# A change to a kernel

A Trainium2 kernel in raw Bass. Each change is traced through the code before it is run; then its result is given, and at the end why.

## The inputs

From the reference program:

~~~python
kernel_name = 'mk_early_fusion_d1_tok_img1024_r4_4797b3'
~~~

The reference program's inputs, by name, type and shape:

~~~text
x: float32 [16, 3, 96, 96]
txt: float32 [16, 128, 256]
L0_tok_W_lin: float32 [256, 768]
L0_tok_b_lin: float32 [256]
L0_tok_class_token: float32 [1, 1, 256]
L0_tok_position_embeddings: float32 [1, 37, 256]
L0_attn_Wq: float32 [256, 256]
L0_attn_Wk: float32 [256, 64]
L0_attn_Wv: float32 [256, 64]
L0_attn_Wo: float32 [256, 256]
L0_ffn_w1: float32 [1024, 256]
L0_ffn_conv_w: float32 [1024, 1, 3]
L0_ffn_conv_b: float32 [1024]
L0_ffn_w2: float32 [256, 1024]
~~~

## The kernel

This version passes the check below. Parts that the changes do not touch are left out, as marked.

~~~python
import numpy as np
from contextlib import ExitStack
import concourse.bass as bass
from concourse import mybir
F32 = mybir.dt.float32
BF16 = mybir.dt.bfloat16
F32R = mybir.dt.float32r
U16 = mybir.dt.uint16
I8 = mybir.dt.int8
ALU = mybir.AluOpType
ACT = mybir.ActivationFunctionType
AX = mybir.AxisListType
B = 16
CH, IMG, PATCH = 3, 96, 16
GRID = IMG // PATCH
NPATCH = GRID * GRID
TXT = 128
SEQ = 1 + NPATCH + TXT
D = 256
# ... lines 20 to 22 left out
HID = 1024
# ... lines 24 to 28 left out
PAIRS = B // 2
T = 2 * SEQ
NT = 3
TT = T // NT
KD = D // 128
MH = HID // 128
QB = 30
NB = T // QB
QP = REP * QB
KW = QB + 2 * HALF_WINDOW
SLOTS = 4
GROUPS = [range(g, min(g + SLOTS, NB)) for g in range(0, NB, SLOTS)]
NG = len(GROUPS)
VS = 2 * HD
HALFC = MH // 2
QK = HKV * HD
QC = REP * QK
# ... lines 46 to 48 left out
LOADS = 4
PER_LOAD = B // LOADS
LROWS = PER_LOAD * CH * GRID
KP = CH * PATCH * PATCH // 128
NTOK = B * NPATCH
# ... lines 54 to 60 left out
def tok_pieces(s):
    out = []
    for b in range(B):
        lo, hi = max(NPATCH * b, TOK_AT[s]), min(NPATCH * (b + 1), TOK_AT[s + 1])
        if lo < hi:
            t, row = ((0, 1), (1, SEQ - TT + 1))[b % 2]
            out.append((lo - TOK_AT[s], hi - lo, b // 2, t, row + lo - NPATCH * b))
    return out
def tok_tiles(n):
    return [s for s in range(TOKT) if any(p[2] == n for p in tok_pieces(s))]
C_ID = 0
C_REST = 128
C_ROPE = C_REST
C_KVM = C_ROPE + NT * 2 * HD
C_MAGIC = C_KVM + HKV
C_HOT = C_MAGIC + 1
# ... lines 77 to 149 stand in the diff
    for kv in range(HKV):
        for part in range(2):
            c[QK * part + HD * kv:QK * part + HD * (kv + 1), C_KVM + kv] = 1.0
    c[:, C_MAGIC] = MAGIC
    at = np.arange(C_END - C_HOT)
    c[at % NPATCH, C_HOT + at] = 1.0
    c[NPATCH, C_HOT:C_END] = 1.0
    inv = (1.0 / 10000.0 ** (np.arange(0, HD, 2, dtype=np.float32) / np.float32(HD))).astype(np.float32)
    pos = (np.arange(T) % SEQ).astype(np.float32)
# ... lines 159 to 165 left out
    masks = np.zeros((NB, QB, KW), np.float32)
    for j in range(NB):
# ... lines 168 to 170 left out
    masks = np.repeat(masks, REP, axis=1).transpose(1, 0, 2).reshape(QP, NB * KW)
    bits = (np.ascontiguousarray(masks).view(np.uint32) >> 16).astype(np.uint16)
    return c, bits
def build(nc, x, txt, ident_d, lin_d, pos_d, cls_d, consts, wqk_d, maskbits, wo_d, conv_d, w1, w2, out):
    with ExitStack() as ctx:
# ... lines 176 to 196 left out
        mask_sb = sb("mask_sb", [QP, NB * KW], U16)
        mask_v = mask_sb[:, :].bitcast(BF16).rearrange("p (j k) -> p j k", j=NB)
# ... lines 199 to 202 left out
        wqk = sb("wqk", [128, KD, QKC + QK])
        wo_sb = sb("wo_sb", [128, 2, D])
        conv = sb("conv", [128, MH, 4])
        cw, cb = conv[:, :, 0:3], conv[:, :, 3]
        w1T = sb("w1T", [128, KD, HID])
        w2T = sb("w2T", [128, MH, D], BF16)
# ... lines 209 to 213 left out
        raw, at = carve(shared, 0, LROWS, [LOADS, PATCH * IMG])
        srt, at = carve(shared, at, LROWS, [2, GRID, PATCH * PATCH])
        u, at = carve(shared, 0, 128, [MH, T])
        th, at = carve(shared, at, 128, [HALFC, T])
        gm, at = carve(shared, at, 128, [3, T])
        g8, at = carve(shared, at, 128, [MH, T], I8)
        gq, at = carve(shared, at, 128, [MH, T], BF16)
        xn2, at = carve(shared, at, TT, [NT, D])
        diag, at = carve(shared, at, TT, [T])
        wn = sb("wn", [128, MH * D + 2 * HID])
        pixT, at = carve(wn, 0, 128, [KP, NTOK])
        w1n, at = carve(wn, 0, 128, [MH, D])
        w2n, at = carve(wn, at, 128, [2, HID])
        w1q = sb("w1q", [128, MH, D], BF16)
# ... lines 228 to 232 left out
        h = sb("h", [TT, PAIRS, NT, D])
        st1 = sb("st1", [TT, NT, 6])
        mv1 = sb("mv1", [TT, NT, 2])
        ve1 = sb("ve1", [TT, NT])
        rs1 = sb("rs1", [TT, NT])
        xn = sb("xn", [TT, NT, D])
        xnT = sb("xnT", [128, KD, T])
# ... lines 240 to 246 left out
        vw = [sb(f"vw{i}", [KW, NB, VS, HKV]) for i in range(2)]
# ... lines 248 to 256 left out
        ve2 = sb("ve2", [TT, NT])
        rs2 = sb("rs2", [TT, NT])
        am1 = sb("am1", [TT, 4, NT])
        xT_hi = sb("xT_hi", [128, KD, T])
        xT_lo = sb("xT_lo", [128, KD, T])
# ... lines 262 to 271 left out
        def xs_bank(n, k):
            return (Z_BANKS if n < PAIRS - 1 else (F_BANK, N_BANK))[k]
        def up_bank(n, m):
            return Z_BANKS[m % 2] if n < PAIRS - 1 else (*S_BANKS, PT_BANK, C_BANK)[m % 4]
        def down_bank(n, t):
            return Z_BANKS[t % 2] if n < PAIRS - 1 else (*Z_BANKS, S_BANKS[0])[t]
        def k_bank(n, part):
            return F_BANK if n else (C_BANK, N_BANK)[part]
# ... lines 280 to 294 left out
        stats1, aggr1, var1, rstd1, xn_made = (sem(s) for s in ("stats1", "aggr1", "var1", "rstd1", "xn_made"))
        xn_turned, xn_kept = sem("xn_turned"), sem("xn_kept")
# ... lines 297 to 305 left out
        stats2, aggr2, var2, rstd2, xn2_made = (sem(s) for s in ("stats2", "aggr2", "var2", "rstd2", "xn2_made"))
        max1, clip1, scale1, undo1, x_rounded, xs_made = (sem(s) for s in (
            "max1", "clip1", "scale1", "undo1", "x_rounded", "xs_made"))
        xs_turned, x_high, x_low = sem("xs_turned"), sem("x_high"), sem("x_low")
        up_done, mid_tap, left_tap, conv_done, tanhed, silued = (sem(s) for s in (
            "up_done", "mid_tap", "left_tap", "conv_done", "tanhed", "silued"))
        part_maxed, g_maxed, max_turned, max2, clip2, scale2, undo2, diag_made = (sem(s) for s in (
            "part_maxed", "g_maxed", "max_turned", "max2", "clip2", "scale2", "undo2", "diag_made"))
# ... lines 314 to 347 left out
        def _(sp):
            xv = x.rearrange("b c (hp py) w -> (b c hp) (py w)", py=PATCH)
            def load_img(i):
                sp.dma_start(raw[:, i, :], xv[LROWS * i:LROWS * (i + 1), :]).then_inc(img_in[i], 16)
            load_img(0)
            sp.dma_start(wlT[:, :, :], lin_d).then_inc(wlin_in, 16)
            for p0, p1, t, b, r0 in TXT_PARTS:
                sp.dma_start(h[p0:p1, 0, t, :], txt_v[b, r0:r0 + p1 - p0, 0, :]).then_inc(txt_first, 16)
            for i in range(1, LOADS):
                load_img(i)
            def move_tokens(s):
                sp.wait_ge(tok_kept, s + 1)
                for r, cnt, n, t, row in tok_pieces(s):
                    sp.dma_start(h[row:row + cnt, n, t, :], tokp[r:r + cnt, s % 2, :]).then_inc(tok_in[s], 16)
            def load_w12():
                sp.wait_ge(tok_summed, TOKT)
                sp.dma_start(w1n[:, :, :], w1.rearrange("(m p) d -> p m d", p=128)).then_inc(w12_in, 16)
                sp.dma_start(w2n[:, :, :], w2.rearrange("(t p) h -> p t h", p=128)).then_inc(w12_in, 16)
            sp.wait_ge(cls_made, 1)
            sp.dma_start(h[first2:first2 + 1, :, 1, :], h[0:1, :, 0, :]).then_inc(cls_moved, 16)
            move_tokens(0)
            for p0, p1, t, b, r0 in TXT_PARTS:
                sp.dma_start(h[p0:p1, 1:PAIRS, t, :], txt_v[b, r0:r0 + p1 - p0, 1:PAIRS, :]).then_inc(txt_rest, 16)
            def load_v(n):
                sp.wait_ge(v_ones, 1)
                if n >= 2:
                    sp.wait_ge(ctx_done, NB * (n - 1))
                for t in range(NT):
                    sp.wait_ge(qk_kept, NT * n + t + 1)
                    for j in [j for j, tile in V_PARTS if tile == t]:
                        a, b = max(key_start(j), TT * t), min(key_start(j) + KW, TT * (t + 1))
                        sp.dma_start(vw[n % 2][a - key_start(j):b - key_start(j), j, 0:HD, :].rearrange("p h v -> p (h v)"),
                                     qk[a - TT * t:b - TT * t, t, QKC:]).then_inc(v_in[n % 2], 16)
# ... lines 381 to 394 stand in the diff
        def _(pool):
            nc.gpsimd.memset(half_neg[:, :], -0.5).then_inc(zeroed, 1)
            nc.gpsimd.memset(vw[0][:, :, :, :], 0.0)
            nc.gpsimd.memset(vw[1][:, :, :, :], 0.0).then_inc(zeroed, 1)
            pool.wait_ge(zeroed, 2)
            nc.gpsimd.memset(vw[0][:, :, HD, :], 1.0)
            nc.gpsimd.memset(vw[1][:, :, HD, :], 1.0)
            nc.gpsimd.memset(ones[:, :], 1.0).then_inc(v_ones, 1)
            pool.wait_ge(cls_in, 16)
# ... lines 404 to 419 stand in the diff
                o.then_inc(xn_made, 1)
            def rope(n, t):
                heads = HQ + HKV
                pool.wait_ge(qk_kept, NT * n + t + 1)
                if t:
                    pool.wait_ge(q_split[t - 1], n + 1)
                elif n > 1:
                    pool.wait_ge(q_split[NT - 1], n)
                elif n:
                    pool.wait_ge(q_split[0], 1)
                q_v = qk[:, t, 0:QKC].rearrange("p (h d) -> p h d", h=heads)
                nc.gpsimd.tensor_tensor(rc[:, :].rearrange("p (h d) -> p h d", h=heads), q_v,
                                        rope_tab[:, t, 0, :].unsqueeze(1).to_broadcast([TT, heads, HD]), ALU.mult)
                nc.gpsimd.tensor_tensor(rsn[:, :].rearrange("p (h d) -> p h d", h=heads), q_v,
                                        rope_tab[:, t, 1, :].unsqueeze(1).to_broadcast([TT, heads, HD]),
                                        ALU.mult).then_inc(rope_parts[t], 1)
                pool.wait_ge(rope_parts[t], n + 1)
                for e in range(2):
                    o = nc.gpsimd.tensor_tensor(qkr[:, e::2], rc[:, e::2], rsn[:, 1 - e::2], ALU.add)
                o.then_inc(roped[t], 1)
                pool.wait_ge(roped[t], n + 1)
                if n:
                    pool.wait_ge(q_turned if t < NT - 1 else k_turned, NT * n if t < NT - 1 else 2 * n)
                    if t < NT - 1:
                        pool.wait_ge(k_turned, 2 * n)
                r_v = qkr[:, :].rearrange("p (g c) -> p g c", c=QK)
                s_v = qsp[:, t, 0:2 * QKC].rearrange("p (g a c) -> p g a c", a=2, c=QK)
                nc.gpsimd.tensor_scalar(s_v[:, :, 0, :].bitcast(F32R), r_v, 1.0, 1.0, ALU.mult, ALU.mult)
                nc.gpsimd.tensor_scalar(qsp[:, t, 2 * QKC:].bitcast(F32R), qkr[:, QC:], 1.0, 1.0,
                                        ALU.mult, ALU.mult).then_inc(q_high[t], 1)
                pool.wait_ge(q_high[t], n + 1)
# ... lines 451 to 459 stand in the diff
                for t in range(NT):
                    o = nc.gpsimd.tensor_scalar(xn2[:, t, :], h[:, n, t, :], mv2[:, t, 0:1], rs2[:, t:t + 1],
                                                ALU.subtract, ALU.mult)
                o.then_inc(xn2_made, 1)
            def dequant_x(n):
                pool.wait_ge(undo1, n + 1)
                pool.wait_ge(x_rounded, n + 1)
                for t in range(NT):
# ... lines 468 to 484 stand in the diff
            act.dma_start(posb[:, :], pos_d).then_inc(pos_in, 16)
            act.dma_start(clsb[:, :, :], cls_d).then_inc(cls_in, 16)
            act.dma_start(cst[:, C_REST:C_END], consts).then_inc(consts_in, 16)
            act.dma_start(wqk[:, :, :], wqk_d).then_inc(wqk_in, 16)
            def sort_pix_act(i):
                act.wait_ge(img_in[i], 16)
                if i >= 2:
                    act.wait_ge(pix_turned, 2 * (i - 1))
                nc.scalar.copy(*sort_pix(i, GRID // 2, GRID)).then_inc(sorted_a, 1)
# ... lines 494 to 498 left out
            def keep_patch(s):
# ... lines 500 to 509 left out
            keep_patch(0)
            def keep_xn(n, k):
                act.wait_ge(xn_turned, KD * n + k + 1)
# ... lines 513 to 515 left out
            def keep_qk(n, t):
# ... lines 517 to 521 left out
            def keep_q(n, t):
                act.wait_ge(q_turned, NT * n + t + 1)
                if n >= 2:
                    act.wait_ge(scored, NB * (n - 1))
                nc.scalar.copy(q_hl[n % 2][:, t * TT:(t + 1) * TT, :].bitcast(F32R),
                               q_bank(n, t)[:, 0:REP * TT].rearrange("p (r c) -> p c r", r=REP)).then_inc(q_kept, 1)
            def keep_k(n, part):
                act.wait_ge(k_turned, 2 * n + part + 1)
                if n >= 2:
                    act.wait_ge(scored, NB * (n - 1))
                for kv in range(HKV):
                    o = nc.scalar.activation(kbd[n % 2][:, part, kv, :].bitcast(F32R), k_bank(n, part)[:, 0:T], ACT.Copy,
                                             scale=kvmask[:, kv:kv + 1])
                o.then_inc(k_kept, 1)
            def exp(n, j):
                g = NB * n + j
# ... lines 538 to 542 left out
            def keep_p(n, j):
                g = NB * n + j
# ... lines 545 to 548 left out
            def keep_ctx(n, k):
                js = GROUPS[k]
                act.wait_ge(ctx_done, NB * n + js[-1] + 1)
                if n or k:
                    act.wait_ge(ctx_turned, NG * n + k)
                nc.scalar.copy(ctxT[:, 0:len(js) * QP], C_BANK[:, 0:len(js) * QP]).then_inc(ctx_kept, 1)
            def keep_sel(n, k):
                js = GROUPS[k]
# ... lines 557 to 559 left out
                nc.scalar.copy(ctxP[:, :, js[0] * QB:(js[-1] + 1) * QB],
                               N_BANK[:, 0:len(js) * QP // 2].rearrange("p (q c) -> p c q", c=2)).then_inc(sel_kept, 1)
            def quant_x(n):
                act.wait_ge(scale1, n + 1)
                for t in range(NT):
                    o = nc.scalar.activation(xn2[:, t, :], xn2[:, t, :], ACT.Identity, bias=magic[0:TT, :],
                                             scale=am1[:, 2, t:t + 1])
                o.then_inc(x_rounded, 1)
            def high_x(n):
                act.wait_ge(xs_turned, n + 1)
                if n:
                    act.wait_ge(up_done, MH * n)
                for k in range(KD):
                    o = nc.scalar.copy(xT_hi[:, k, :].bitcast(F32R), xs_bank(n, k)[:, 0:T])
                o.then_inc(x_high, 1)
            def mid(n, m):
                act.wait_ge(up_done, MH * n + m + 1)
# ... lines 577 to 580 left out
            def tanh(n, p):
                ms = slice(HALFC * p, HALFC * (p + 1))
                act.wait_ge(conv_done, MH * n + HALFC * (p + 1))
# ... lines 584 to 586 left out
            def conv_g(n, p):
                ms = slice(HALFC * p, HALFC * (p + 1))
                act.wait_ge(g_scaled, NP * n + p + 1)
                if n:
                    act.wait_ge(down_done, NT * n)
                nc.scalar.copy(gq[:, ms, :], g8[:, ms, :]).then_inc(g_kept, 1)
            def keep_ternary(s):
                act.wait_ge(w_turned, s + 1)
                src = Z_BANKS[s % 2][:, :].bitcast(BF16)
                if s < 2:
                    nc.scalar.copy(w1T[:, s, :].bitcast(F32R), src).then_inc(w_kept, 1)
# ... lines 598 to 639 stand in the diff
            link_count = [0]
            def link(o):
                link_count[0] += 1
                o.then_inc(setup_chain, 1)
                dve.wait_ge(setup_chain, link_count[0])
            dve.wait_ge(ident_in, 16)
            nc.vector.tensor_copy(identb[:, :], ident).then_inc(identb_made, 1)
            nc.vector.tensor_scalar(neg_id[:, :].bitcast(F32R), ident[0:QP, 0:QP], -1.0, None,
                                    ALU.mult).then_inc(neg_made, 1)
# ... lines 649 to 660 left out
            def abs_w(n):
# ... lines 662 to 665 left out
            def ternary(n, part):
                w, tern = ((w1n, w1q), (w2n, w2q))[n]
                if n == 0 and part == 0:
# ... lines 669 to 674 left out
                if part == 0:
                    link(nc.vector.tensor_scalar(w[:, :, :], w[:, :, :], wstat[:, 2 + n:3 + n], MAGIC, ALU.mult, ALU.add))
                elif part == 1:
# ... lines 678 to 680 left out
            def stats1_of(n):
                wait_inputs(dve, n)
                if n:
                    dve.wait_ge(xn_made, n)
                for t in range(NT):
                    o = nc.vector.bn_stats(st1[:, t, :], h[:, n, t, :])
                o.then_inc(stats1, 1)
                dve.wait_ge(stats1, n + 1)
                for t in range(NT):
                    o = nc.vector.bn_aggr(mv1[:, t, :], st1[:, t, :])
# ... lines 691 to 700 stand in the diff
                heads = HQ + HKV
                rot, swap, both = pr[0:TT, 0, 0:QKC], pr[0:TT, 1, 0:QKC], pr[0:TT, 2, 0:QKC]
                dve.wait_ge(qk_kept, t + 1)
                if t == 2:
                    dve.wait_ge(q_split[1], 1)
                q_v = qk[:, t, 0:QKC].rearrange("p (h d) -> p h d", h=heads)
                nc.vector.tensor_tensor(rot.rearrange("p (h d) -> p h d", h=heads), q_v,
                                        rope_tab[:, t, 0, :].unsqueeze(1).to_broadcast([TT, heads, HD]), ALU.mult)
                nc.vector.tensor_tensor(swap.rearrange("p (h d) -> p h d", h=heads), q_v,
                                        rope_tab[:, t, 1, :].unsqueeze(1).to_broadcast([TT, heads, HD]),
                                        ALU.mult).then_inc(rope_parts[t], 1)
                dve.wait_ge(rope_parts[t], 1)
                for e in range(2):
                    o = nc.vector.tensor_tensor(both[:, e::2], rot[:, e::2], swap[:, 1 - e::2], ALU.add)
                o.then_inc(roped[t], 1)
                dve.wait_ge(roped[t], 1)
                r_v = both.rearrange("p (g c) -> p g c", c=QK)
                s_v = qsp[:, t, 0:2 * QKC].rearrange("p (g a c) -> p g a c", a=2, c=QK)
                nc.vector.tensor_copy(s_v[:, :, 0, :].bitcast(F32R), r_v)
                nc.vector.tensor_copy(qsp[:, t, 2 * QKC:].bitcast(F32R), both[:, QC:]).then_inc(q_high[t], 1)
                dve.wait_ge(q_high[t], 1)
                nc.vector.tensor_tensor(s_v[:, :, 1, :].bitcast(F32R), r_v, s_v[:, :, 0, :],
                                        ALU.subtract).then_inc(q_split[t], 1)
            def keep_k_first():
                dve.wait_ge(k_turned, 2)
                for kv in range(HKV):
                    o = nc.vector.tensor_scalar(kbd[0][:, 1, kv, :].bitcast(F32R), k_bank(0, 1)[:, 0:T],
                                                kvmask[:, kv:kv + 1], None, ALU.mult)
                o.then_inc(k_kept, 1)
            def max_s(n, j):
                g = NB * n + j
# ... lines 732 to 737 left out
            def norm(n, k):
                cnt = len(GROUPS[k])
# ... lines 740 to 746 left out
            def add_att(n, t):
                dve.wait_ge(wo_done, NT * n + t + 1)
                nc.vector.tensor_tensor(h[:, n, t, :], N_BANK[0:TT, 0:D], h[:, n, t, :], ALU.add).then_inc(h1_made, 1)
                dve.wait_ge(h1_made, NT * n + t + 1)
                nc.vector.bn_stats(st2[:, t, :], h[:, n, t, :]).then_inc(stats2, 1)
            def var_2(n):
                dve.wait_ge(stats2, NT * (n + 1))
                if n:
                    dve.wait_ge(xn2_made, n)
                for t in range(NT):
                    o = nc.vector.bn_aggr(mv2[:, t, :], st2[:, t, :])
# ... lines 758 to 773 stand in the diff
                o.then_inc(x_rounded, 1)
                dve.wait_ge(x_rounded, n + 1)
                for t in range(NT):
                    o = nc.vector.tensor_scalar(xn2[:, t, :], xn2[:, t, :], MAGIC, am1[:, 3, t:t + 1],
                                                ALU.subtract, ALU.mult)
                o.then_inc(xs_made, 1)
            def max_x(n):
                dve.wait_ge(xn2_made, n + 1)
# ... lines 782 to 791 left out
            def low_x(n):
                dve.wait_ge(x_high, n + 1)
                if n:
                    dve.wait_ge(up_done, MH * n)
                for k in range(KD):
# ... lines 797 to 799 left out
            def taps(n, m):
                z_v = up_bank(n, m)[:, 0:T].rearrange("p (b s) -> p b s", b=2)
                u_v = u[:, m, :].rearrange("p (b s) -> p b s", b=2)
                dve.wait_ge(mid_tap, MH * n + m + 1)
                nc.vector.scalar_tensor_tensor(out=u_v[:, :, 1:SEQ], in0=z_v[:, :, 0:S1], scalar=cw[:, m, 0:1],
                                               in1=u_v[:, :, 1:SEQ], op0=ALU.mult, op1=ALU.add).then_inc(left_tap, 1)
                dve.wait_ge(left_tap, MH * n + m + 1)
                nc.vector.scalar_tensor_tensor(out=u_v[:, :, 0:S1], in0=z_v[:, :, 1:SEQ], scalar=cw[:, m, 2:3],
                                               in1=u_v[:, :, 0:S1], op0=ALU.mult, op1=ALU.add).then_inc(conv_done, 1)
            def silu(n, p):
# ... lines 810 to 813 left out
            def max_g(n, p):
# ... lines 815 to 823 left out
            def scale_2(n):
# ... lines 825 to 832 left out
                nc.vector.reciprocal(am2[:, 2, :], am2[:, 1, :]).then_inc(scale2, 1)
                nc.vector.tensor_scalar(am2[:, 3, :], am2[:, 1, :], w2s[0:TT, 0:1], None, ALU.mult).then_inc(undo2, 1)
                dve.wait_ge(scale2, n + 1)
# ... lines 836 to 841 left out
            def quant_g(n, p):
                ms = slice(HALFC * p, HALFC * (p + 1))
                dve.wait_ge(scale_spread, n + 1)
                if n:
                    dve.wait_ge(g_kept, NP * (n - 1) + p + 1)
                nc.vector.tensor_tensor(g8[:, ms, :], u[:, ms, :],
                                        xs_bank(n, 1)[:, 0:T].unsqueeze(1).to_broadcast([128, HALFC, T]),
                                        ALU.mult).then_inc(g_scaled, 1)
            def add_ffn(n, t):
                dve.wait_ge(down_done, NT * n + t + 1)
                if t == 0:
# ... lines 853 to 904 stand in the diff
            pe.wait_ge(ident_in, 16)
            def turn_pix(i):
                pe.wait_ge(sorted_v, i + 1)
                pe.wait_ge(sorted_a, i + 1)
                if i:
                    pe.wait_ge(pix_kept_a, i)
                    pe.wait_ge(pix_kept_v, i)
                for half in range(2):
# ... lines 913 to 916 left out
            def patch(s):
# ... lines 918 to 926 left out
                shift = C_HOT + lo % NPATCH
                nc.tensor.matmul(dst, cst[0:POSR, shift:shift + hi - lo], posb[:, :],
                                 start=False, stop=True).then_inc(tok_summed, 1)
            turn_pix(0)
# ... lines 931 to 940 left out
            def turn_ternary(s):
# ... lines 942 to 947 left out
                for m in range(MH):
# ... lines 949 to 951 left out
            def turn_xn(n, k):
                if k == 0:
                    pe.wait_ge(xn_made, n + 1)
                    if n:
                        pe.wait_ge(k_kept, 2 * n)
                elif n:
                    pe.wait_ge(xn_kept, KD * n + k)
                for t in range(NT):
                    o = nc.tensor.transpose(xn_bank(n, k)[:, t * TT:(t + 1) * TT], xn[:, t, k * 128:(k + 1) * 128],
                                            ident[0:TT, 0:TT])
                o.then_inc(xn_turned, 1)
            def project(n, t):
                if t == 0:
                    pe.wait_ge(xn_kept, KD * (n + 1))
                elif n:
                    pe.wait_ge(qk_kept, NT * n + t)
                for k in range(KD):
                    o = nc.tensor.matmul(qk_bank(n, t)[0:TT, 0:QKC + QK], xnT[:, k, t * TT:(t + 1) * TT], wqk[:, k, :],
                                         start=(k == 0), stop=(k == KD - 1))
                o.then_inc(qk_done, 1)
            def turn_q(n, t):
# ... lines 973 to 983 left out
            def turn_k(n, part):
                if n == 0:
                    for t in range(NT):
                        pe.wait_ge(q_split[t], 1)
                    if part:
                        pe.wait_ge(q_kept, 1)
                elif part == 0:
                    pe.wait_ge(q_kept, NT * (n + 1))
                else:
                    pe.wait_ge(k_kept, 2 * n + part)
                at = 2 * QC + QK * part
                for t in range(NT):
                    o = nc.tensor.transpose(k_bank(n, part)[:, t * TT:(t + 1) * TT], qsp[:, t, at:at + 2 * QK], ident[0:TT, 0:TT])
                o.then_inc(k_turned, 1)
            def scores(n, j):
                g = NB * n + j
# ... lines 1000 to 1013 left out
                for part in range(2):
                    o = nc.tensor.matmul(dst, q_hl[n % 2][:, j * QB:(j + 1) * QB, :].bitcast(F32R),
                                         kbd[n % 2][:, part, :, k0:k0 + KW].bitcast(F32R), start=False, stop=(part == 1))
                o.then_inc(scored, 1)
            def shift(n, j):
                g = NB * n + j
# ... lines 1020 to 1023 left out
            def turn_p(n, j):
                g = NB * n + j
# ... lines 1026 to 1032 left out
            def context(n, j):
                g = NB * n + j
# ... lines 1035 to 1045 left out
            def turn_ctx(n, k):
# ... lines 1047 to 1049 left out
                for c in range(len(GROUPS[k])):
                    o = nc.tensor.transpose(N_BANK[0:QP, c * 128:(c + 1) * 128], ctxT[:, c * QP:(c + 1) * QP], ident)
                o.then_inc(ctx_turned, 1)
            def select(n, k):
                pe.wait_ge(ctx_normed, NG * n + k + 1)
                half = QP // 2
                for c in range(len(GROUPS[k])):
# ... lines 1057 to 1060 left out
            def out_proj(n, t):
# ... lines 1062 to 1068 left out
            def turn_xs(n):
# ... lines 1070 to 1073 left out
                elif n < PAIRS - 1:
                    pe.wait_ge(ffn_added, NT * n)
                for k in range(KD):
# ... lines 1077 to 1079 left out
                o.then_inc(xs_turned, 1)
            def up(n, m):
                banks_free = 2 if n < PAIRS - 1 else 4
                if m < banks_free:
                    pe.wait_ge(x_low, n + 1)
                else:
                    pe.wait_ge(conv_done, MH * n + m - banks_free + 1)
                dst = up_bank(n, m)[:, 0:T]
                for k in range(KD):
                    w = w1T[:, k, m * 128:(m + 1) * 128].bitcast(F32R)
                    nc.tensor.matmul(dst, w, xT_hi[:, k, :].bitcast(F32R), start=(k == 0), stop=False)
                    o = nc.tensor.matmul(dst, w, xT_lo[:, k, :].bitcast(F32R), start=False, stop=(k == KD - 1))
                o.then_inc(up_done, 1)
            def turn_max(n):
# ... lines 1094 to 1097 left out
            def spread(n):
                pe.wait_ge(diag_made, n + 1)
                nc.tensor.matmul(xs_bank(n, 1)[:, 0:T], ones[0:TT, :], diag, start=True, stop=True).then_inc(scale_spread, 1)
            def down(n, t):
                pe.wait_ge(g_kept, NP * (n + 1))
                if n == PAIRS - 1:
                    pe.wait_ge(ffn_added, NT * n)
                elif t == 2:
                    pe.wait_ge(ffn_added, NT * n + 1)
                for m in range(MH):
# ... lines 1108 to 1153 stand in the diff
    import concourse.bacc as _bacc
    from concourse import mybir as _mybir
    from concourse.bass_utils import run_bass_kernel_spmd as _run
    nc = _bacc.Bacc("TRN2", target_bir_lowering=False, num_devices=1)
    table, masks = constants()
    wq = inputs["L0_attn_Wq"].reshape(KD, 128, HKV, REP, HD).transpose(1, 0, 3, 2, 4).reshape(128, KD, QC)
    wk = inputs["L0_attn_Wk"].reshape(KD, 128, QK).transpose(1, 0, 2)
    wv = inputs["L0_attn_Wv"].reshape(KD, 128, HKV, HD).transpose(1, 0, 3, 2).reshape(128, KD, QK)
    pos = inputs["L0_tok_position_embeddings"].reshape(POSR, D)
    conv_w, conv_b = inputs["L0_ffn_conv_w"].reshape(HID, 3), inputs["L0_ffn_conv_b"].reshape(HID, 1)
    laid_out = {
# ... lines 1165 to 1174 left out
        "conv": _np.concatenate([conv_w, conv_b], axis=1).reshape(MH, 128, 4).transpose(1, 0, 2),
# ... lines 1176 to 1179 left out
    for name, a in laid_out.items():
        a = _np.ascontiguousarray(a)
        arrays[f"in_{name}"] = a
        args.append(nc.dram_tensor(f"in_{name}", a.shape, _mybir.dt.from_np(a.dtype), kind="ExternalInput").ap())
# ... lines 1184 to 1187 left out
~~~

## The check

Each version is built for the chip and then run in the instruction-level simulator with its race detector on. The run must end, and the outputs must be finite and agree with the reference within bounds. A version can fail by a data race, a semaphore race, a deadlock, NaN or inf, wrong values, a read of memory that it has not written, or a refusal by the build. The simulator fills memory that was never written with NaN and refuses most reads of bytes that still belong to an earlier tile. The race detector takes semaphore waits and drains, with what follows from them, as order. Queue order serves between TensorE's matmuls and transposes, except in the row-tile case below; on another engine it does not order a compute instruction's write after an earlier compute instruction's read, whatever the distance. It also counts as data races, when nothing orders them, two engines on one PSUM bank and 32-partition quadrant, reads included; two matmuls from different row tiles of one tiling mode into one bank and quadrant; and two Pool instructions in which different Q7 cores both read or both write the same 16 partitions, the cores being counted from each operand's start partition. A wait on an engine's compute instruction covers its earlier compute instructions. Most reads of SBUF or PSUM bytes last written under another tensor's name are refused, padding included.

## Change 1, to the kernel above

~~~diff
--- before.py
+++ after.py
@@ -77,73 +77,93 @@
 C_END = C_HOT + 128 + NPATCH
 V_PARTS = [(j, t) for j in range(NB) for t in range(NT)
            if key_start(j) < TT * (t + 1) and key_start(j) + KW > TT * t]
-Q = 4
+Q = 32
 STEP = Q * NB
 NP = 2
-TURN_XN = (-43, -41)
-PROJECT = (-39, -35, -31)
-TURN_Q = (-27, -19, -11)
-TURN_K = (-7, -3)
-SCORES = tuple(Q * j for j in range(NB))
-SHIFT = tuple(Q * j + 4 for j in range(NB))
-TURN_P = tuple(Q * j + 6 for j in range(NB))
-CONTEXT = tuple(Q * j + 8 for j in range(NB))
-CTX_END = [CONTEXT[js[-1]] for js in GROUPS]
-TURN_CTX = tuple(q + 3 for q in CTX_END)
-SELECT = tuple(q + 7 for q in CTX_END)
-OUT_PROJ = tuple(q + 11 for q in CTX_END)
-TURN_XS = (74,)
-UP = tuple(80 + 2 * m for m in range(MH))
-TURN_MAX = (104,)
-SPREAD = (106,)
-DOWN = (112, 114, 116)
-KEEP_XN = (-42, -40)
-KEEP_QK = (-38, -34, -30)
-KEEP_Q = (-26, -18, -10)
-KEEP_K = (-6, -2)
-EXP = tuple(Q * j + 4 for j in range(NB))
-KEEP_P = tuple(Q * j + 6 for j in range(NB))
-KEEP_CTX = tuple(q + 1 for q in CTX_END)
-KEEP_SEL = tuple(q + 8 for q in CTX_END)
-QUANT_X = (68,)
-HIGH_X = (75,)
-MID = tuple(81 + 2 * m for m in range(MH))
-TANH = (90, 97)
-CONV_G = (109, 110)
-STATS1 = (-52,)
-MAX_S = tuple(Q * j + 1 for j in range(NB))
-NORM = tuple(q + 4 for q in CTX_END)
-ADD_ATT = tuple(q + 12 for q in CTX_END)
-VAR2 = (61,)
-MAX_X = (66,)
-LOW_X = (76,)
-TAPS = tuple(82 + 2 * m for m in range(MH))
-SILU = (92, 98)
-MAX_G = (94, 99)
-SCALE2 = (105,)
-QUANT_G = (107, 108)
-ADD_FFN = (113, 115, 117)
-NORM1 = (-47,)
-ROPE = (-37, -30, -22)
-NORM2 = (62,)
-DEQUANT_X = (69,)
-LOAD_V = (-33,)
-STORE = (118,)
-FIRST, LAST = -52, (PAIRS - 1) * STEP + 120
-SORT_V, SORT_A = (-45, -28, -20), (-41, -27, -19)
-TURN_PIX = (-30, -24, -16)
-KEEP_PIX_V, KEEP_PIX_A = (-29, -21, -14), (-28, -20, -13)
-PATCHES = (-25, 0, 4, 8)
-KEEP_PATCH = tuple(q + 1 for q in PATCHES)
-MOVE_TOK, LOAD_W12 = KEEP_PATCH, KEEP_PATCH[-1:]
-ABS_W, SUM_W = (34, 38), (39,)
-TERNARY = (42, 44, 46, 50, 52, 54)
-TURN_W = (48, 52, 57, 61)
-KEEP_W = (49, 53, 58, 62)
-def due(q, times):
-    return [(n, k) for n in range(PAIRS) for k, t in enumerate(times) if t + STEP * n == q]
-def once(q, times):
-    return [k for k, t in enumerate(times) if t == q]
+ORDER = {
+    'pe.turn_xn': ((-344, -328), {}),
+    'pe.project': ((-312, -280, -248), {}),
+    'pe.turn_q': ((-216, -152, -88), {}),
+    'pe.turn_k': ((-56, -24), {}),
+    'pe.scores': ((0, 32, 64, 96, 128, 160, 192, 224, 256, 288, 320), {}),
+    'pe.shift': ((32, 64, 96, 128, 160, 192, 224, 256, 288, 320, 352), {}),
+    'pe.turn_p': ((48, 80, 112, 144, 176, 208, 240, 272, 304, 336, 368), {}),
+    'pe.context': ((64, 96, 128, 160, 192, 224, 256, 288, 320, 352, 384), {}),
+    'pe.turn_ctx': ((184, 312, 408), {}),
+    'pe.select': ((216, 344, 440), {}),
+    'pe.out_proj': ((248, 376, 472), {}),
+    'pe.turn_xs': ((592,), {}),
+    'pe.up': ((640, 656, 672, 688, 704, 720, 736, 752), {}),
+    'pe.turn_max': ((832,), {}),
+    'pe.spread': ((848,), {}),
+    'pe.down': ((896, 912, 928), {}),
+    'act.keep_xn': ((-336, -320), {}),
+    'act.keep_qk': ((-304, -272, -240), {}),
+    'act.keep_q': ((-208, -144, -80), {}),
+    'act.keep_k': ((-48, -16), {0: (-48, None)}),
+    'act.exp': ((32, 64, 96, 128, 160, 192, 224, 256, 288, 320, 352), {}),
+    'act.keep_p': ((48, 80, 112, 144, 176, 208, 240, 272, 304, 336, 368), {}),
+    'act.keep_ctx': ((168, 296, 392), {}),
+    'act.keep_sel': ((224, 352, 448), {}),
+    'act.quant_x': ((544,), {7: (None,)}),
+    'act.high_x': ((600,), {}),
+    'act.mid': ((648, 664, 680, 696, 712, 728, 744, 760), {}),
+    'act.tanh': ((720, 776), {}),
+    'act.conv_g': ((872, 880), {}),
+    'dve.stats1': ((-416,), {1: (-360,)}),
+    'dve.max_s': ((8, 40, 72, 104, 136, 168, 200, 232, 264, 296, 328), {}),
+    'dve.norm': ((192, 320, 416), {}),
+    'dve.add_att': ((256, 384, 480), {}),
+    'dve.var2': ((488,), {}),
+    'dve.max_x': ((528,), {}),
+    'dve.low_x': ((608,), {}),
+    'dve.taps': ((656, 672, 688, 704, 720, 736, 752, 768), {}),
+    'dve.silu': ((736, 784), {}),
+    'dve.max_g': ((752, 792), {}),
+    'dve.scale2': ((840,), {}),
+    'dve.quant_g': ((856, 864), {}),
+    'dve.add_ffn': ((904, 920, 936), {}),
+    'dve.norm1': ((None,), {0: (-414,)}),
+    'dve.rope': ((None, None, None), {0: (None, -240, -176)}),
+    'dve.keep_k': ((None, None), {0: (None, -16)}),
+    'dve.norm2': ((None,), {7: (490,)}),
+    'dve.quant_x': ((None,), {7: (530,)}),
+    'pool.rstd1': ((-376,), {1: (-352,)}),
+    'pool.norm1': ((-375,), {0: (None,), 1: (-351,)}),
+    'pool.rope': ((-296, -240, -176), {0: (-296, None, None)}),
+    'pool.rstd2': ((496,), {}),
+    'pool.norm2': ((497,), {7: (None,)}),
+    'pool.dequant_x': ((552,), {7: (None,)}),
+    'sp.load_v': ((-264,), {0: (-160,)}),
+    'sp.store': ((944,), {}),
+}
+ONCE = {
+    'dve.sort_v': (-360, -224, -160),
+    'act.sort_a': (-328, -216, -152),
+    'pe.turn_pix': (-240, -192, -128),
+    'dve.keep_pix_v': (-232, -168, -112),
+    'act.keep_pix_a': (-224, -160, -104),
+    'pe.patches': (-200, 0, 32, 64),
+    'act.keep_patch': (-192, 8, 40, 72),
+    'sp.move_tok': (-192, 8, 40, 72),
+    'sp.load_w12': (72,),
+    'dve.abs_w': (272, 304),
+    'pe.sum_w': (312,),
+    'dve.ternary': (336, 352, 368, 400, 416, 432),
+    'pe.turn_w': (384, 416, 456, 488),
+    'act.keep_w': (392, 424, 464, 496),
+}
+def times_of(name):
+    if name in ONCE:
+        return [(t, k) for k, t in enumerate(ONCE[name])]
+    usual, single = ORDER[name]
+    return [(STEP * n + t, (n, k)) for n in range(PAIRS) for k, t in enumerate(single.get(n, usual)) if t is not None]
+TICKS = sorted({t for name in (*ORDER, *ONCE) for t, _ in times_of(name)})
+def due(name):
+    at = {}
+    for t, item in times_of(name):
+        at.setdefault(t, []).append(item)
+    return at
 def constants():
     c = np.zeros((128, C_END), np.float32)
     c[:, C_ID:C_ID + 128] = np.eye(128, dtype=np.float32)
@@ -381,14 +401,16 @@
             def store(n):
                 sp.wait_ge(ffn_added, NT * (n + 1))
                 sp.dma_start(out_v[n], h[:, n, :, :]).then_inc(stored, 16)
-            for q in range(FIRST, LAST):
-                for n, _ in due(q, LOAD_V):
+            work = {name: due("sp." + name) for name in (
+                "load_v", "move_tok", "load_w12", "store")}
+            for q in TICKS:
+                for n, _ in work["load_v"].get(q, ()):
                     load_v(n)
-                for s in once(q, MOVE_TOK):
+                for s in work["move_tok"].get(q, ()):
                     move_tokens(s + 1)
-                for _ in once(q, LOAD_W12):
+                for _ in work["load_w12"].get(q, ()):
                     load_w12()
-                for n, _ in due(q, STORE):
+                for n, _ in work["store"].get(q, ()):
                     store(n)
             sp.wait_ge(stored, 16 * PAIRS)
         @block.gpsimd
@@ -404,16 +426,15 @@
             nc.gpsimd.tensor_tensor(h[0:1, :, 0, :], clsb[:, 0:1, :].to_broadcast([1, PAIRS, D]),
                                     clsb[:, 1:2, :].to_broadcast([1, PAIRS, D]), ALU.add).then_inc(cls_made, 1)
             pool.wait_ge(consts_in, 16)
-            def rstd(var, n, ve, rs, done):
+            def rstd(n, var, ve, rs, made, done):
                 pool.wait_ge(var, n + 1)
+                if n:
+                    pool.wait_ge(made, n)
                 nc.gpsimd.tensor_tensor(rs[:, :], ve[:, :], half_neg[:, :], ALU.pow).then_inc(done, 1)
             def norm1(n):
-                rstd(var1, n, ve1, rs1, rstd1)
                 if n:
                     pool.wait_ge(xn_turned, KD * n)
                 pool.wait_ge(rstd1, n + 1)
-                if n == 0:
-                    return
                 for t in range(NT):
                     o = nc.gpsimd.tensor_scalar(xn[:, t, :], h[:, n, t, :], mv1[:, t, 0:1], rs1[:, t:t + 1],
                                                 ALU.subtract, ALU.mult)
@@ -451,9 +472,6 @@
                 nc.gpsimd.tensor_tensor(s_v[:, :, 1, :].bitcast(F32R), r_v, s_v[:, :, 0, :],
                                         ALU.subtract).then_inc(q_split[t], 1)
             def norm2(n):
-                rstd(var2, n, ve2, rs2, rstd2)
-                if n == PAIRS - 1:
-                    return
                 if n:
                     pool.wait_ge(xs_turned, n)
                 pool.wait_ge(rstd2, n + 1)
@@ -468,17 +486,21 @@
                     o = nc.gpsimd.tensor_scalar(xn2[:, t, :], xn2[:, t, :], MAGIC, am1[:, 3, t:t + 1],
                                                 ALU.subtract, ALU.mult)
                 o.then_inc(xs_made, 1)
-            for q in range(FIRST, LAST):
-                for n, _ in due(q, NORM1):
+            work = {name: due("pool." + name) for name in (
+                "rstd1", "norm1", "rstd2", "norm2", "dequant_x", "rope")}
+            for q in TICKS:
+                for n, _ in work["rstd1"].get(q, ()):
+                    rstd(n, var1, ve1, rs1, xn_made, rstd1)
+                for n, _ in work["norm1"].get(q, ()):
                     norm1(n)
-                for n, _ in due(q, NORM2):
+                for n, _ in work["rstd2"].get(q, ()):
+                    rstd(n, var2, ve2, rs2, xn2_made, rstd2)
+                for n, _ in work["norm2"].get(q, ()):
                     norm2(n)
-                for n, _ in due(q, DEQUANT_X):
-                    if n < PAIRS - 1:
-                        dequant_x(n)
-                for n, t in due(q, ROPE):
-                    if n or t == 0:
-                        rope(n, t)
+                for n, _ in work["dequant_x"].get(q, ()):
+                    dequant_x(n)
+                for n, t in work["rope"].get(q, ()):
+                    rope(n, t)
         @block.scalar
         def _(act):
             act.dma_start(cst[:, 0:C_REST], ident_d).then_inc(ident_in, 16)
@@ -598,42 +620,42 @@
                 else:
                     nc.scalar.copy(w2T[:, :, (s - 2) * 128:(s - 1) * 128],
                                    src.rearrange("p (m d) -> p m d", m=MH)).then_inc(w_kept, 1)
-            for q in range(FIRST, LAST):
-                for n, j in due(q, EXP):
+            work = {name: due("act." + name) for name in (
+                "exp", "keep_xn", "keep_qk", "keep_q", "keep_ctx", "keep_sel", "quant_x", "high_x", "mid", "keep_p", "keep_k", "tanh", "conv_g", "keep_w", "sort_a", "keep_pix_a", "keep_patch")}
+            for q in TICKS:
+                for n, j in work["exp"].get(q, ()):
                     exp(n, j)
-                for n, k in due(q, KEEP_XN):
+                for n, k in work["keep_xn"].get(q, ()):
                     keep_xn(n, k)
-                for n, t in due(q, KEEP_QK):
+                for n, t in work["keep_qk"].get(q, ()):
                     keep_qk(n, t)
-                for n, t in due(q, KEEP_Q):
+                for n, t in work["keep_q"].get(q, ()):
                     keep_q(n, t)
-                for n, k in due(q, KEEP_CTX):
+                for n, k in work["keep_ctx"].get(q, ()):
                     keep_ctx(n, k)
-                for n, k in due(q, KEEP_SEL):
+                for n, k in work["keep_sel"].get(q, ()):
                     keep_sel(n, k)
-                for n, _ in due(q, QUANT_X):
-                    if n < PAIRS - 1:
-                        quant_x(n)
-                for n, _ in due(q, HIGH_X):
+                for n, _ in work["quant_x"].get(q, ()):
+                    quant_x(n)
+                for n, _ in work["high_x"].get(q, ()):
                     high_x(n)
-                for n, m in due(q, MID):
+                for n, m in work["mid"].get(q, ()):
                     mid(n, m)
-                for n, j in due(q, KEEP_P):
+                for n, j in work["keep_p"].get(q, ()):
                     keep_p(n, j)
-                for n, part in due(q, KEEP_K):
-                    if n or part == 0:
-                        keep_k(n, part)
-                for n, p in due(q, TANH):
+                for n, part in work["keep_k"].get(q, ()):
+                    keep_k(n, part)
+                for n, p in work["tanh"].get(q, ()):
                     tanh(n, p)
-                for n, p in due(q, CONV_G):
+                for n, p in work["conv_g"].get(q, ()):
                     conv_g(n, p)
-                for s in once(q, KEEP_W):
+                for s in work["keep_w"].get(q, ()):
                     keep_ternary(s)
-                for i in once(q, SORT_A):
+                for i in work["sort_a"].get(q, ()):
                     sort_pix_act(i + 1)
-                for i in once(q, KEEP_PIX_A):
+                for i in work["keep_pix_a"].get(q, ()):
                     keep_pix(i + 1)
-                for s in once(q, KEEP_PATCH):
+                for s in work["keep_patch"].get(q, ()):
                     keep_patch(s + 1)
         @block.vector
         def _(dve):
@@ -691,10 +713,12 @@
                 o.then_inc(aggr1, 1)
                 dve.wait_ge(aggr1, n + 1)
                 nc.vector.tensor_scalar(ve1[:, :], mv1[:, :, 1], LN_EPS, None, ALU.add).then_inc(var1, 1)
-            def norm1_first():
-                dve.wait_ge(rstd1, 1)
-                for t in range(NT):
-                    o = nc.vector.tensor_scalar(xn[:, t, :], h[:, 0, t, :], mv1[:, t, 0:1], rs1[:, t:t + 1],
+            def norm1(n):
+                dve.wait_ge(rstd1, n + 1)
+                if n:
+                    dve.wait_ge(xn_turned, KD * n)
+                for t in range(NT):
+                    o = nc.vector.tensor_scalar(xn[:, t, :], h[:, n, t, :], mv1[:, t, 0:1], rs1[:, t:t + 1],
                                                 ALU.subtract, ALU.mult)
                 o.then_inc(xn_made, 1)
             def rope_first(t):
@@ -758,16 +782,15 @@
                 o.then_inc(aggr2, 1)
                 dve.wait_ge(aggr2, n + 1)
                 nc.vector.tensor_scalar(ve2[:, :], mv2[:, :, 1], LN_EPS, None, ALU.add).then_inc(var2, 1)
-            def norm2_last():
-                n = PAIRS - 1
+            def norm2(n):
                 dve.wait_ge(rstd2, n + 1)
-                dve.wait_ge(xs_turned, n)
+                if n:
+                    dve.wait_ge(xs_turned, n)
                 for t in range(NT):
                     o = nc.vector.tensor_scalar(xn2[:, t, :], h[:, n, t, :], mv2[:, t, 0:1], rs2[:, t:t + 1],
                                                 ALU.subtract, ALU.mult)
                 o.then_inc(xn2_made, 1)
-            def quant_x_last():
-                n = PAIRS - 1
+            def quant_x(n):
                 dve.wait_ge(undo1, n + 1)
                 for t in range(NT):
                     o = nc.vector.tensor_scalar(xn2[:, t, :], xn2[:, t, :], am1[:, 2, t:t + 1], MAGIC, ALU.mult, ALU.add)
@@ -853,52 +876,52 @@
                     dve.wait_ge(undo2, n + 1)
                 nc.vector.scalar_tensor_tensor(out=h[:, n, t, :], in0=down_bank(n, t)[0:TT, 0:D], scalar=am2[:, 3, t:t + 1],
                                                in1=h[:, n, t, :], op0=ALU.mult, op1=ALU.add).then_inc(ffn_added, 1)
-            for q in range(FIRST, LAST):
-                for n, j in due(q, MAX_S):
+            work = {name: due("dve." + name) for name in (
+                "max_s", "norm", "add_att", "stats1", "norm1", "rope", "keep_k", "var2", "norm2", "max_x", "quant_x", "low_x", "taps", "silu", "max_g", "scale2", "quant_g", "add_ffn", "sort_v", "keep_pix_v", "abs_w", "ternary")}
+            for q in TICKS:
+                for n, j in work["max_s"].get(q, ()):
                     max_s(n, j)
-                for n, k in due(q, NORM):
+                for n, k in work["norm"].get(q, ()):
                     norm(n, k)
-                for n, t in due(q, ADD_ATT):
+                for n, t in work["add_att"].get(q, ()):
                     add_att(n, t)
-                for n, _ in due(q, STATS1):
+                for n, _ in work["stats1"].get(q, ()):
                     stats1_of(n)
-                    if n == 0:
-                        norm1_first()
-                for n, t in due(q, ROPE):
-                    if n == 0 and t:
-                        rope_first(t)
-                for n, part in due(q, KEEP_K):
-                    if n == 0 and part:
-                        keep_k_first()
-                for n, _ in due(q, VAR2):
+                for n, _ in work["norm1"].get(q, ()):
+                    norm1(n)
+                for n, t in work["rope"].get(q, ()):
+                    rope_first(t)
+                for n, part in work["keep_k"].get(q, ()):
+                    keep_k_first()
+                for n, _ in work["var2"].get(q, ()):
                     var_2(n)
-                    if n == PAIRS - 1:
-                        norm2_last()
-                for n, _ in due(q, MAX_X):
+                for n, _ in work["norm2"].get(q, ()):
+                    norm2(n)
+                for n, _ in work["max_x"].get(q, ()):
                     max_x(n)
-                    if n == PAIRS - 1:
-                        quant_x_last()
-                for n, _ in due(q, LOW_X):
+                for n, _ in work["quant_x"].get(q, ()):
+                    quant_x(n)
+                for n, _ in work["low_x"].get(q, ()):
                     low_x(n)
-                for n, m in due(q, TAPS):
+                for n, m in work["taps"].get(q, ()):
                     taps(n, m)
-                for n, p in due(q, SILU):
+                for n, p in work["silu"].get(q, ()):
                     silu(n, p)
-                for n, c in due(q, MAX_G):
+                for n, c in work["max_g"].get(q, ()):
                     max_g(n, c)
-                for n, _ in due(q, SCALE2):
+                for n, _ in work["scale2"].get(q, ()):
                     scale_2(n)
-                for n, p in due(q, QUANT_G):
+                for n, p in work["quant_g"].get(q, ()):
                     quant_g(n, p)
-                for n, t in due(q, ADD_FFN):
+                for n, t in work["add_ffn"].get(q, ()):
                     add_ffn(n, t)
-                for i in once(q, SORT_V):
+                for i in work["sort_v"].get(q, ()):
                     sort_pix_dve(i + 1)
-                for i in once(q, KEEP_PIX_V):
+                for i in work["keep_pix_v"].get(q, ()):
                     keep_pix(i + 1)
-                for n in once(q, ABS_W):
+                for n in work["abs_w"].get(q, ()):
                     abs_w(n)
-                for s in once(q, TERNARY):
+                for s in work["ternary"].get(q, ()):
                     ternary(s // 3, s % 3)
         @block.tensor
         def _(pe):
@@ -1108,46 +1131,48 @@
                     o = nc.tensor.matmul(down_bank(n, t)[0:TT, 0:D], gq[:, m, t * TT:(t + 1) * TT], w2T[:, m, :],
                                          start=(m == 0), stop=(m == MH - 1))
                 o.then_inc(down_done, 1)
-            for q in range(FIRST, LAST):
-                for n, j in due(q, SHIFT):
+            work = {name: due("pe." + name) for name in (
+                "shift", "context", "scores", "turn_p", "turn_xn", "project", "turn_q", "turn_k", "turn_ctx", "select", "out_proj", "turn_xs", "up", "turn_max", "spread", "down", "turn_pix", "patches", "sum_w", "turn_w")}
+            for q in TICKS:
+                for n, j in work["shift"].get(q, ()):
                     shift(n, j)
-                for n, j in due(q, CONTEXT):
+                for n, j in work["context"].get(q, ()):
                     context(n, j)
-                for n, j in due(q, SCORES):
+                for n, j in work["scores"].get(q, ()):
                     scores(n, j)
-                for n, j in due(q, TURN_P):
+                for n, j in work["turn_p"].get(q, ()):
                     turn_p(n, j)
-                for n, k in due(q, TURN_XN):
+                for n, k in work["turn_xn"].get(q, ()):
                     turn_xn(n, k)
-                for n, t in due(q, PROJECT):
+                for n, t in work["project"].get(q, ()):
                     project(n, t)
-                for n, t in due(q, TURN_Q):
+                for n, t in work["turn_q"].get(q, ()):
                     turn_q(n, t)
-                for n, part in due(q, TURN_K):
+                for n, part in work["turn_k"].get(q, ()):
                     turn_k(n, part)
-                for n, k in due(q, TURN_CTX):
+                for n, k in work["turn_ctx"].get(q, ()):
                     turn_ctx(n, k)
-                for n, k in due(q, SELECT):
+                for n, k in work["select"].get(q, ()):
                     select(n, k)
-                for n, t in due(q, OUT_PROJ):
+                for n, t in work["out_proj"].get(q, ()):
                     out_proj(n, t)
-                for n, _ in due(q, TURN_XS):
+                for n, _ in work["turn_xs"].get(q, ()):
                     turn_xs(n)
-                for n, m in due(q, UP):
+                for n, m in work["up"].get(q, ()):
                     up(n, m)
-                for n, _ in due(q, TURN_MAX):
+                for n, _ in work["turn_max"].get(q, ()):
                     turn_max(n)
-                for n, _ in due(q, SPREAD):
+                for n, _ in work["spread"].get(q, ()):
                     spread(n)
-                for n, t in due(q, DOWN):
+                for n, t in work["down"].get(q, ()):
                     down(n, t)
-                for i in once(q, TURN_PIX):
+                for i in work["turn_pix"].get(q, ()):
                     turn_pix(i + 1)
-                for s in once(q, PATCHES):
+                for s in work["patches"].get(q, ()):
                     patch(s + 1)
-                for _ in once(q, SUM_W):
+                for _ in work["sum_w"].get(q, ()):
                     sum_weights()
-                for s in once(q, TURN_W):
+                for s in work["turn_w"].get(q, ()):
                     turn_ternary(s)
 def kernel(**inputs):
     import numpy as _np
~~~

### Trace

1. Diff, hunk by hunk.
- Constants: `Q` 4 → 32, so `STEP` = 352; the tuples become `ORDER` and `ONCE`; `due` now builds a dict per name; `TICKS` replaces `range(FIRST, LAST)`.
- SP: loops over `TICKS`; pair 0's `load_v` is at -160.
- Pool: `rstd` gains a `made` wait and leaves `norm1`/`norm2`; the guards on `n` leave the bodies.
- ACT: the loop only.
- DVE: `norm1`, `norm2` and `quant_x` take `n` and get ticks of their own; loop.
- PE: the loop only.
No buffer, bank, shape or access pattern changes.

2. Sizes. `SEQ` = 1+36+128 = 165, `T` = 330, `NB` = 11, `PAIRS` = 8, `NT` = 3, `KD` = 2. Old `STEP` is 44, and 44·8 = 352. `GROUPS` end at j = 3, 7, 10, so old `CTX_END` = 20, 36, 48.

3. Are the tables the old ones times 8? PE: -43,-41 → -344,-328; project -39,-35,-31 → -312,-280,-248; turn_q -216,-152,-88; turn_k -56,-24; shift 32j+32; turn_p 32j+48; context 32j+64; turn_ctx 23,39,51 → 184,312,408; select 27,43,55 → 216,344,440; out_proj 31,47,59 → 248,376,472; turn_xs 592; up 640+16m; 832, 848; down 896,912,928. All match.
ACT: keep_ctx 21,37,49 → 168,296,392; keep_sel 28,44,56 → 224,352,448; quant_x 544; high_x 600; mid 648+16m; tanh 720,776; conv_g 872,880; the other rows match. DVE: max_s 8+32j; norm 192,320,416; add_att 256,384,480; 488, 528, 608; taps 656+16m; silu 736,784; max_g 752,792; 840; 856,864; add_ffn 904,920,936. All match. `ONCE`: all fourteen rows are eight times the old ones (ternary 42..54 → 336..432, turn_w 48,52,57,61 → 384,416,456,488).

4. Is an item dropped or doubled? The old guards were `n < PAIRS - 1` for Pool norm2, dequant and ACT quant: each has `{7: (None,)}`, and DVE has norm2 at 490 and quant_x at 530 for pair 7 alone. Pool rope keeps only t=0 for pair 0, while DVE rope has (None, -240, -176). keep_k of pair 0 splits as ACT part 0, DVE part 1. Pool norm1 skips pair 0 and DVE makes it at -414. rstd1 and rstd2 run for all eight pairs. Each key of `ORDER` and `ONCE` appears in its engine's `work` list, and each body loop reads a listed key.

5. Do same-tick orders survive? The loops in SP, ACT, DVE and PE keep their old sequence. Pool's ticks modulo 352 are rstd1 328, norm1 329, rope 56,112,176, rstd2 144, norm2 145, dequant 200: no ties. Each keeps its old place.
So the real moves are: `stats1` of pair 1 (-64 → -8 absolute), rstd1/norm1 of pair 1 (-24 → 0 and 1), `load_v(0)` (-264 → -160), and the split DVE norms and `quant_x`.

6. stats1(1) at 352-360 = -8. DVE passes `keep_k_first` (-16) first and then this, before `max_s(0,0)` at 8. `stats1_of(1)` waits `xn_made` ≥ 1, which DVE's own norm1(0) gave. It then writes `mv1` and `ve1`; their last readers for pair 0 were norm1(0) on DVE and rstd(0) on Pool, the latter passed by `dve.wait_ge(rstd1, n + 1)`. Its consumers are Pool at 0 and 1, and PE `turn_xn(1,0)` at 8, which waits `xn_made` ≥ 2. `wait_inputs` is not printed; the token tile that pair 1 may need second is moved at -192, ahead of this point. Can `keep_k_first` now block it? It waits `k_turned` ≥ 2, from PE at -24, which needs `q_split` from ticks up to -176 and `q_kept`. Nothing there needs pair 1's stats.

7. Pool at 0: `rstd(1)` waits `var1` ≥ 2, then `xn_made` ≥ 1. Both precede it. Generally `made` ≥ n comes from norm1(n-1), earlier in Pool's own stream for n ≥ 2, so it cannot block on itself. For rstd2(7), `xn2_made` ≥ 7 is Pool's norm2(6) at 2112+497 = 2609, against 2960. This wait also closes the rewrite of `rs` against its reader. norm1(n) then waits `xn_turned` ≥ 2n and `rstd1` ≥ n+1: `xn` is free and `rs1` complete, so removing the call from its body loses no wait.

8. Does `xn_made` have unordered increments from two engines? The first is DVE's, the second Pool's after `pool.wait_ge(made, n)` with n = 1. For `xn2_made` the eighth is DVE's after `rstd2` ≥ 8, which Pool gives after waiting for seven. Closed in both cases.

9. DVE tail of pair 7: var2 at 2464+488 = 2952, norm2 at 2954. Pair 6's `scale_2` sits at 2112+840 = 2952, so it now runs between them, where norm2 used to precede it. scale_2(6) uses `am2` and, by its semaphores, `diag`; `xn2` is a separate carve (`xn2, at`, then `diag, at`). It needs `turn_max(6)` at 2944 on PE, which needs nothing of norm2(7).
norm2(7) at 2954 waits for `rstd2` ≥ 8, whose Pool tick is 2960. An inversion, but a tick is only an issue order per engine: Pool has nothing left before it that wants DVE work after var2(7). It also waits `xs_turned` ≥ 7, from PE at 2704. It closes.

10. quant_x(7) at 2994 follows max_x(7) at 2992; pair 6 has DVE ticks 864 and 904 relative, 2976 and 3016, so nothing comes between. Its waits `undo1` ≥ 8 and, inside, `x_rounded` ≥ 8 are as before; the first seven increments are ACT's, and pair 7 has no ACT one.

11. norm1(0) at -414: DVE has nothing between -416 and -414. It waits `rstd1` ≥ 1, which Pool issues after `pool.wait_ge(consts_in, 16)`; DVE's later reads of `rope_tab` and `kvmask` keep that order.

12. SP: `load_v(0)` at -160 now follows `move_tokens(1)` at -192, which waits `tok_kept` ≥ 2. That is ACT `keep_patch(1)` at -192 after PE `patch(1)` at -200. Could either need `v_in`? V is wanted by context(0,0) at 64 and perhaps by the next `keep_qk` at 352-304 = 48, both later. `load_v(0)` still waits `v_ones` and `qk_kept` ≥ t+1. `load_v(1)` at 88 is still after `load_w12` at 72, whose wait is `tok_summed`, from PE at 64. No cycle.

13. Names: the call `rstd(n, var1, ve1, rs1, xn_made, rstd1)` matches `(n, var, ve, rs, made, done)`. The local `shift` inside `patch` does not rebind the PE function. Whether an omitted line still uses a removed tuple cannot be seen.

14. Weighing: the tables keep every order but four moves, each still guarded by counts. The riskiest is norm2(7) behind scale_2(6), closed by `dve.wait_ge(rstd2, n + 1)` together with `xs_turned`. The remaining doubt lies in the omitted wait lines. The forecast is a pass.

Verdict before the run: it passes the check (chance of passing: 94 in 100).

### Result

The version passed the check.

## Why change 1 passed

A near version deadlocked:

~~~text
DeadlockException: Deadlock detected!
simulate(): machine quiescent with 8 timeline(s) still parked — deadlock:
  Core 0: ACT waits for PE, PE waits for PL, PL waits for ACT.
  Core 0: ACT is stuck at I-811 (EventSemaphore, just before kernel.py:537): xn_turned (Sem144) is 2 and must be >= 3. PE I-3604 (Matmult, kernel.py:983) would add 1, but comes 3 instructions after I-3601, where PE is stuck; 13 more instructions would add to it.
[cut]
~~~

From that version to this one:

~~~diff
--- before.py
+++ after.py
@@ -111,5 +111,5 @@
     'act.tanh': ((720, 776), {}),
     'act.conv_g': ((872, 880), {}),
-    'dve.stats1': ((-416,), {1: (24,)}),
+    'dve.stats1': ((-416,), {1: (-360,)}),
     'dve.max_s': ((8, 40, 72, 104, 136, 168, 200, 232, 264, 296, 328), {}),
     'dve.norm': ((192, 320, 416), {}),
@@ -129,6 +129,6 @@
     'dve.norm2': ((None,), {7: (490,)}),
     'dve.quant_x': ((None,), {7: (530,)}),
-    'pool.rstd1': ((-376,), {1: (32,)}),
-    'pool.norm1': ((-375,), {0: (None,), 1: (33,)}),
+    'pool.rstd1': ((-376,), {1: (-352,)}),
+    'pool.norm1': ((-375,), {0: (None,), 1: (-351,)}),
     'pool.rope': ((-296, -240, -176), {0: (-296, None, None)}),
     'pool.rstd2': ((496,), {}),
~~~

The most fragile place is pair 1's normalisation, whose ticks are set apart from the usual ones. PE reaches `turn_xn(1,0)` at 352 - 344 = 8 and waits `pe.wait_ge(xn_made, n + 1)`, that is 2. Pool gives the second increment in `norm1(1)`. Its next work is `rope(1,0)` at 352 - 296 = 56, with `pool.wait_ge(qk_kept, NT * n + t + 1)`, that is 4, which needs that transpose, the projection and ACT's copy.

Here `'pool.norm1': ((-375,), {0: (None,), 1: (-351,)})` puts `norm1(1)` at 1. `rstd` is at 0 and DVE's `stats1_of(1)` at -8, so Pool supplies `xn_made` before it blocks on `qk_kept`.

The near version had 24, 32 and 33, so ticks 376, 384 and 385. Pool met `rope(1,0)` at 56 first. The message gives ACT stuck with `xn_turned` at 2, needing 3: `keep_xn(1,0)`. It also gives the ring: ACT waits for PE, PE for Pool, Pool for ACT. The waits on `xn_made` and `qk_kept` are the likely other two sides; the message as printed does not name them. DVE's `stats1_of(1)` at 376 also lay behind `max_s` items that need PE's scores. The deciding rule is in the code: each engine issues in tick order, and a wait blocks everything after it.

On a chip. No chip run of this version is shown, and a pass in the simulator leaves that open.

The trace in hindsight. The forecast was right. Step 6 decided it: it puts `stats1_of(1)` at -8, Pool at 0 and 1, and `turn_xn(1,0)` at 8. Step 5 gives Pool's rope residue 56, but no step says that `norm1(1)` must precede `rope(1,0)` because of `qk_kept`, which is the cycle in the near run. Step 14 names `norm2(7)` as riskiest instead; that inversion (2954 against 2960) does close as traced.



Steps resting on lines left out: 6 (`wait_inputs` and the token tile bounds), 9 (`turn_max`, `scale_2`) and 12 (V's consumers). The pass settles these in the simulator, and also step 13's doubt about removed tuple names.

To carry over. When a static issue table gives one item its own tick, check on each in-order engine that the item producing a count is issued before any item whose wait depends, through other engines, on that count.
